# Weight-split work moved to ScalarE and GpSimd, PSUM bank plan for the second block's up projection, and reordering of the low-part and transpose steps

A Trainium2 kernel in raw Bass, reviewed for correctness before it was run.

## The reference

~~~python
import numpy as np
import jax
import jax.numpy as jnp
def _softmax(x, axis=-1):
    return jax.nn.softmax(x, axis=axis)
def _gelu(x):
    return jax.nn.gelu(x, approximate=True)
def _silu(x):
    return jax.nn.silu(x)
def _sigmoid(x):
    return jax.nn.sigmoid(x)
def _layernorm(x, axis=-1, eps=1e-05):
    m = jnp.mean(x, axis=axis, keepdims=True)
    v = jnp.var(x, axis=axis, keepdims=True)
    return (x - m) / jnp.sqrt(v + eps)
def _scatter_add(tgt, idx, src, axis=0):
    return tgt.at[idx].add(src)
def _segment_sum(src, seg, n):
    return jax.ops.segment_sum(src, seg, n)
kernel_name = 'mk_cond_resid_d2_seqx_r8_7426c0'
def setup_inputs(seed: int=0):
    np.random.seed(seed)
    _w = jnp.asarray
    def _rec_inputs():
        import jax
        import jax.numpy as jnp
        _rk = jax.random.key(seed)
        x = -0.000125 + 0.9999 * jax.random.normal(jax.random.fold_in(_rk, 1), (64, 32, 512), jnp.float32)
        _lenS = 32 - jax.random.randint(jax.random.fold_in(_rk, 7), (64,), 0, max(1, 32 // 4) + 1, jnp.int32)
        _lenS2 = 32 - jax.random.randint(jax.random.fold_in(_rk, 8), (64,), 0, max(1, 32 // 4) + 1, jnp.int32)
        itok_B_0_7 = jax.random.randint(jax.random.fold_in(_rk, 11), (64,), 0, 8, jnp.int32)
        itok_B_4_50 = jax.random.randint(jax.random.fold_in(_rk, 12), (64,), 4, 51, jnp.int32)
        return (x, itok_B_0_7, itok_B_4_50)
    x, itok_B_0_7, itok_B_4_50 = _rec_inputs()
    def _L0_cond_setup():
        import jax, jax.numpy as jnp
        import numpy as np
        TOP_K = 2
        LANG_BIAS = 5.0
        SCALING = 32.0 / 16.0
        LANGUAGE_PAD_ID = -1
        key = jax.random.key(seed)
        ks = jax.random.split(key, 6)
        B, T, D, O, E, R = (4, 256, 512, 512, 8, 16)
        x = jax.random.normal(ks[0], (B, T, D), dtype=jnp.float32)
        language_ids = jax.random.randint(ks[1], (B,), 0, E).astype(jnp.int64)
        W = jax.random.normal(ks[2], (O, D), dtype=jnp.float32) * (1.0 / np.sqrt(D))
        Wr = jax.random.normal(ks[3], (E, D), dtype=jnp.float32) * (1.0 / np.sqrt(D))
        A = jax.random.normal(ks[4], (E, R, D), dtype=jnp.float32) * (1.0 / np.sqrt(D))
        Bm = jax.random.normal(ks[5], (O, R), dtype=jnp.float32) * 0.0
        Bm = jnp.broadcast_to(Bm, (E, O, R)) + jax.random.normal(ks[5], (E, O, R), dtype=jnp.float32) * 0.02
        return {'x': x, 'language_ids': language_ids, 'W': W, 'Wr': Wr, 'A': A, 'B': Bm}
    _L0_cond_all = _L0_cond_setup()
    _L0_cond_in = {k: v for k, v in _L0_cond_all.items() if k in ('W', 'Wr', 'A', 'B')}
    del _L0_cond_all
    def _L1_cond_setup():
        import jax, jax.numpy as jnp
        import numpy as np
        RANK = 16
        ALPHA = 16.0
        SCALING = ALPHA / RANK
        key = jax.random.key(seed)
        k1, k2, k3, k4 = jax.random.split(key, 4)
        batch, n_tok, d_in, d_out, n_adapters, rank = (8, 256, 512, 512, 64, RANK)
        x = jax.random.normal(k1, (batch, n_tok, d_in), dtype=jnp.float32)
        A = jax.random.normal(k2, (n_adapters, d_out, rank), dtype=jnp.float32) * 0.02
        B = jax.random.normal(k3, (n_adapters, rank, d_in), dtype=jnp.float32)
        adapter_ids = jax.random.randint(k4, (batch,), 0, n_adapters, dtype=jnp.int32)
        return {'x': x, 'A': A, 'B': B, 'adapter_ids': adapter_ids}
    _L1_cond_all = _L1_cond_setup()
    _L1_cond_in = {k: v for k, v in _L1_cond_all.items() if k in ('A', 'B')}
    del _L1_cond_all
    return {'x': x, 'itok_B_0_7': itok_B_0_7, 'itok_B_4_50': itok_B_4_50, 'L0_cond_W': _L0_cond_in['W'], 'L0_cond_Wr': _L0_cond_in['Wr'], 'L0_cond_A': _L0_cond_in['A'], 'L0_cond_B': _L0_cond_in['B'], 'L1_cond_A': _L1_cond_in['A'], 'L1_cond_B': _L1_cond_in['B']}
def reference(x, itok_B_0_7, itok_B_4_50, L0_cond_W, L0_cond_Wr, L0_cond_A, L0_cond_B, L1_cond_A, L1_cond_B):
    import jax
    import jax.numpy as jnp
    def _L0_cond_ref(x, language_ids, W, Wr, A, B):
        import jax, jax.numpy as jnp
        import numpy as np
        TOP_K = 2
        LANG_BIAS = 5.0
        SCALING = 32.0 / 16.0
        LANGUAGE_PAD_ID = -1
        base = jnp.einsum('btd,od->bto', x, W)
        E = Wr.shape[0]
        logits = jnp.einsum('btd,ed->bte', x.astype(jnp.float32), Wr.astype(jnp.float32))
        expert_targets = language_ids
        valid = expert_targets >= 0
        tgt = jnp.where(valid, expert_targets, 0)
        bias = jax.nn.one_hot(tgt, E, dtype=logits.dtype) * LANG_BIAS
        bias = jnp.where(valid[:, None], bias, 0.0)
        logits = logits + bias[:, None, :]
        topw, topi = jax.lax.top_k(logits, TOP_K)
        weights = jax.nn.softmax(topw, axis=-1)
        gates = jnp.sum(jax.nn.one_hot(topi, E, dtype=weights.dtype) * weights[..., None], axis=-2)
        gates = gates.astype(x.dtype)
        h = jnp.einsum('btd,erd->bter', x, A)
        lora_out = jnp.einsum('bter,bte,eor->bto', h, gates, B)
        return base + SCALING * lora_out
    def _L1_cond_ref(x, A, B, adapter_ids):
        import jax, jax.numpy as jnp
        import numpy as np
        RANK = 16
        ALPHA = 16.0
        SCALING = ALPHA / RANK
        B_req = B[adapter_ids]
        A_req = A[adapter_ids]
        Bx = jnp.einsum('bni,bri->bnr', x, B_req)
        out = jnp.einsum('bnr,bor->bno', Bx, A_req)
        return out * SCALING
    x = x + _L0_cond_ref(x, itok_B_0_7, L0_cond_W, L0_cond_Wr, L0_cond_A, L0_cond_B)
    x = x + _L1_cond_ref(x, L1_cond_A, L1_cond_B, itok_B_4_50)
    return x
_drawn_inputs = setup_inputs
def setup_inputs(seed=0):
    import zlib
    import numpy as np
    out = dict(_drawn_inputs(seed))
    spreads = {}
    factors = {'L0_cond_Wr': 5.082}
    for name, (base, spread) in spreads.items():
        noise = np.random.default_rng([zlib.crc32(name.encode()), seed]).standard_normal(out[name].shape)
        drawn = base * np.exp(spread * noise) if base else spread * noise
        out[name] = jnp.asarray(drawn.astype(out[name].dtype))
    for name, factor in factors.items():
        out[name] = (out[name] * factor).astype(out[name].dtype)
    return out
~~~

## The kernel before

This version passed the check below.

~~~python
from contextlib import ExitStack
import concourse.bass as bass
from concourse import mybir
P = 128
F32 = mybir.dt.float32
F32R = mybir.dt.float32r
BF16 = mybir.dt.bfloat16
I32 = mybir.dt.int32
U32 = mybir.dt.uint32
ALU = mybir.AluOpType
ACT = mybir.ActivationFunctionType
LANG_BIAS = 5.0
SCALING0 = 32.0 / 16.0
WARM = 10
def two_block_kernel(nc, x, adapter_id, language_id, w, aw, b0, table, out, *, tokens_per_batch, experts,
                     rank, adapters):
    _, NB, K, TB = x.shape
    D = K * P
    AWN = aw.shape[2]
    H = experts * rank
    TILES = TB // P
    BPG = P // rank
    GT = BPG * tokens_per_batch
    GPB = TB // GT
    NG = NB * GPB
    assert H == P and GPB == 2 and K == 4 and TILES == 4 and 2 * AWN <= 512
    SLOTS = 2 * GPB
    with ExitStack() as ctx:
        def sb(name, shape, dt=F32):
            return ctx.enter_context(nc.sbuf_tensor(name, shape, dt))
        def psum(name):
            return ctx.enter_context(nc.psum_tensor(name, [P, 512], F32))
        def sem(name):
            return ctx.enter_context(nc.semaphore(name))
        xs = sb("xs", [P, NB, K, TB])
        x_hi, x_lo = sb("x_hi", [P, 2, K, TB], F32R), sb("x_lo", [P, 2, K, TB], F32R)
        x1_hi, x1_lo = sb("x1_hi", [P, K, TB], F32R), sb("x1_lo", [P, K, TB], F32R)
        ws = sb("ws", [P, K, K, P])
        w_hi, w_lo = sb("w_hi", [P, K, K, P], F32R), sb("w_lo", [P, K, K, P], F32R)
        aws = sb("aws", [P, K, AWN])
        aw_hl = sb("aw_hl", [P, K, 2, AWN], F32R)
        b0s = sb("b0s", [P, D])
        b0_hi, b0_lo = sb("b0_hi", [P, D], F32R), sb("b0_lo", [P, D], F32R)
        rows = sb("rows", [P, SLOTS, 2, D])
        a1_hi, a1_lo = sb("a1_hi", [P, SLOTS, D], F32R), sb("a1_lo", [P, SLOTS, D], F32R)
        bt_hi, bt_lo = sb("bt_hi", [P, GPB, K, P], F32R), sb("bt_lo", [P, GPB, K, P], F32R)
        aw_rest = sb("aw_rest", [P, 2, AWN])
        hw = sb("hw", [P, TILES, AWN])
        logits = sb("logits", [P, TILES, experts])
        top = sb("top", [P, TILES, 8])
        top_at = sb("top_at", [P, TILES, 8], U32)
        gap = sb("gap", [P, TILES])
        gap_exp = sb("gap_exp", [P, TILES])
        denom = sb("denom", [P, TILES])
        inv = sb("inv", [P, TILES])
        weight = sb("weight", [P, TILES, 2])
        picked = sb("picked", [P, TILES, 2, experts])
        picked_w = sb("picked_w", [P, TILES, 2, experts])
        gate = sb("gate", [P, TILES, experts])
        gated = sb("gated", [P, TILES, H])
        gt_hi, gt_lo = sb("gt_hi", [P, TB], F32R), sb("gt_lo", [P, TB], F32R)
        down = sb("down", [P, GPB, GT])
        down_hi, down_lo = sb("down_hi", [P, GPB, GT], F32R), sb("down_lo", [P, GPB, GT], F32R)
        zeros = sb("zeros", [P, 512], BF16)
        table_warm = sb("table_warm", [P, 1])
        ident = sb("ident", [P, P])
        own_batch = sb("own_batch", [P, BPG])
        expert_no = sb("expert_no", [P, experts])
        part_no = sb("part_no", [P, 1], I32)
        rank_no = sb("rank_no", [P, 1], I32)
        adapter_ids = sb("adapter_ids", [P, NG], I32)
        wrap = sb("wrap", [P, NG], I32)
        wrapped = sb("wrapped", [P, NG], I32)
        clamped = sb("clamped", [P, NG], I32)
        row_at = sb("row_at", [P, NG], I32)
        language_ids = sb("language_ids", [P, NB, TILES], I32)
        is_language = sb("is_language", [P, NB, TILES, experts])
        bias = sb("bias", [P, NB, TILES, experts])
        main = [psum(f"main{i}") for i in range(4)]
        aw_ps = [psum(f"aw_ps{i}") for i in range(2)]
        side = [psum(f"side{i}") for i in range(2)]
        adapter_loaded, language_loaded = sem("adapter_loaded"), sem("language_loaded")
        x0_loaded = [sem(f"x0_loaded{c}") for c in range(K)]
        x_loaded = [None] + [sem(f"x_loaded{t}") for t in range(1, NB)]
        w_loaded = [sem(f"w_loaded{c}") for c in range(K)]
        aw_loaded, b0_loaded = sem("aw_loaded"), sem("b0_loaded")
        rows_loaded = [sem(f"rows_loaded{g}") for g in range(NG)]
        stored = sem("stored")
        const_step, const_ready = sem("const_step"), sem("const_ready")
        x_lo_ready, a1_lo_ready = sem("x_lo_ready"), sem("a1_lo_ready")
        w_hi_ready, aw_hi_ready, b0_hi_ready = sem("w_hi_ready"), sem("aw_hi_ready"), sem("b0_hi_ready")
        x_hi_ready, a1_hi_ready, x1_hi_ready = sem("x_hi_ready"), sem("a1_hi_ready"), sem("x1_hi_ready")
        bt_hi_ready, gt_hi_ready, down_hi_ready = sem("bt_hi_ready"), sem("gt_hi_ready"), sem("down_hi_ready")
        rest_ready, exp_ready = sem("rest_ready"), sem("exp_ready")
        zeros_ready = sem("zeros_ready")
        w_lo_ready, aw_lo_ready, b0_lo_ready = sem("w_lo_ready"), sem("aw_lo_ready"), sem("b0_lo_ready")
        x0_lo_ready, x1_ready, x1_lo_ready = sem("x0_lo_ready"), sem("x1_ready"), sem("x1_lo_ready")
        bt_lo_ready, gt_lo_ready = sem("bt_lo_ready"), sem("gt_lo_ready")
        down_ready, down_lo_ready = sem("down_ready"), sem("down_lo_ready")
        hw_ready, gap_ready, gated_ready = sem("hw_ready"), sem("gap_ready"), sem("gated_ready")
        x2_ready, row_at_ready = sem("x2_ready"), sem("row_at_ready")
        vector_step = sem("vector_step")
        aw_done, base_done, lora_done = sem("aw_done"), sem("base_done"), sem("lora_done")
        gt_done, bt_done, down_done, up_done = sem("gt_done"), sem("bt_done"), sem("down_done"), sem("up_done")
        def up_bank(t, c):
            return (1, 2, 3, 1)[c] if t < NB - 2 else (0, 1, 2, 0)[c]
        last_banks = main + aw_ps + side
        block = ctx.enter_context(nc.Block())
        @block.sync
        def _(sp):
            sp.dma_start(adapter_ids[:], adapter_id).then_inc(adapter_loaded, 16)
            for c in range(K):
                sp.dma_start(xs[:, 0, c, :], x[:, 0, c, :]).then_inc(x0_loaded[c], 16)
            sp.dma_start(aws[:], aw).then_inc(aw_loaded, 16)
            sp.dma_start(ws[:, 1], w[:, 1]).then_inc(w_loaded[1], 16)
            sp.dma_start(language_ids[:], language_id.rearrange("p (t j) -> p t j", t=NB)).then_inc(language_loaded, 16)
            sp.dma_start(ws[:, 2], w[:, 2]).then_inc(w_loaded[2], 16)
            sp.dma_start(b0s[:], b0).then_inc(b0_loaded, 16)
            sp.dma_start(ws[:, 3], w[:, 3]).then_inc(w_loaded[3], 16)
            sp.wait_ge(x_hi_ready, K)
            sp.dma_start(xs[:, 1], x[:, 1]).then_inc(x_loaded[1], 16)
            for t in range(2, NB):
                sp.wait_ge(base_done, t)
                sp.dma_start(xs[:, t], x[:, t]).then_inc(x_loaded[t], 16)
            for t in range(NB - 1):
                for c in range(K):
                    sp.wait_ge(x2_ready, t * K + c + 1)
                    sp.dma_start(out[:, t, c, :], xs[:, t, c, :]).then_inc(stored, 16)
            for i in range(GPB * K):
                g, c = divmod(i, K)
                n = slice(g * GT, (g + 1) * GT)
                sp.wait_ge(x2_ready, (NB - 1) * K + i + 1)
                sp.dma_start(out[:, NB - 1, c, n], xs[:, NB - 1, c, n]).then_inc(stored, 16)
            sp.wait_ge(stored, 16 * (K * (NB - 1) + GPB * K))
        @block.gpsimd
        def _(pool):
            nc.gpsimd.iota(part_no[:], [[0, 1]], base=0, channel_multiplier=1).then_inc(const_ready, 1)
            nc.gpsimd.iota(expert_no[:], [[1, experts]], base=0, channel_multiplier=0,
                           allow_small_or_imprecise_dtypes=True).then_inc(const_ready, 1)
            nc.gpsimd.memset(ident[:], 0.0).then_inc(const_step, 1)
            nc.gpsimd.memset(own_batch[:], 1.0).then_inc(const_step, 1)
            pool.wait_ge(const_step, 2)
            nc.gpsimd.affine_select(out=ident[:], in_=ident[:], compare_op=ALU.not_equal, fill=1.0, base=0,
                                    pattern=[[-1, P]], channel_multiplier=1).then_inc(const_ready, 1)
            nc.gpsimd.affine_select(out=own_batch[:], in_=own_batch[:], compare_op=ALU.is_ge, fill=0.0, base=0,
                                    pattern=[[-rank, BPG]], channel_multiplier=1).then_inc(const_step, 1)
            pool.wait_ge(const_step, 3)
            nc.gpsimd.affine_select(out=own_batch[:], in_=own_batch[:], compare_op=ALU.is_ge, fill=0.0,
                                    base=rank - 1, pattern=[[rank, BPG]],
                                    channel_multiplier=-1).then_inc(const_ready, 1)
            def gather(g):
                if g >= SLOTS:
                    pool.wait_ge(a1_hi_ready, g - SLOTS + 1)
                    pool.wait_ge(a1_lo_ready, g - SLOTS + 1)
                    pool.wait_ge(bt_done, g - SLOTS + 1)
                nc.gpsimd.indirect_dma_start(
                    rows[:, g % SLOTS].rearrange("p a d -> p (a d)"), None, table,
                    bass.IndirectOffsetOnAxis(ap=row_at[:, g:g + 1], axis=0)).then_inc(rows_loaded[g], 16)
            def split_a1(g):
                pool.wait_ge(a1_hi_ready, g + 1)
                if g >= SLOTS:
                    pool.wait_ge(up_done, K * (g // GPB - 1))
                s = g % SLOTS
                nc.gpsimd.tensor_tensor(a1_lo[:, s], rows[:, s, 1], a1_hi[:, s].bitcast(F32),
                                        ALU.subtract).then_inc(a1_lo_ready, 1)
            pool.wait_ge(row_at_ready, 1)
            pool.wait_ge(x_hi_ready, 1)
            for g in range(GPB):
                gather(g)
            pool.wait_ge(x_hi_ready, K + 1)
            for g in range(GPB, SLOTS):
                gather(g)
            for t in range(1, NB + 1):
                if t < NB:
                    for c in range(K):
                        pool.wait_ge(x_hi_ready, t * K + c + 1)
                        if t >= 2 and c == 0:
                            pool.wait_ge(base_done, (t - 1) * K)
                        nc.gpsimd.tensor_tensor(x_lo[:, t % 2, c], xs[:, t, c], x_hi[:, t % 2, c].bitcast(F32),
                                                ALU.subtract).then_inc(x_lo_ready, 1)
                for g in range((t - 1) * GPB, t * GPB):
                    split_a1(g)
                    if g >= 1 and g - 1 + SLOTS < NG:
                        gather(g - 1 + SLOTS)
        @block.scalar
        def _(act):
            act.dma_start(ws[:, 0], w[:, 0]).then_inc(w_loaded[0], 16)
            act.wait_ge(zeros_ready, 1)
            nc.scalar.activation(table_warm[:], zeros[:, 0:1], ACT.Exp)
            def round_hi(dst, src, ready):
                nc.scalar.activation(dst, src, ACT.Copy).then_inc(ready, 1)
            def x_half(t, c):
                if t == 0:
                    act.wait_ge(x0_loaded[c], 16)
                elif c == 0:
                    act.wait_ge(x_loaded[t], 16)
                    if t >= 2:
                        act.wait_ge(base_done, (t - 1) * K)
                round_hi(x_hi[:, t % 2, c], xs[:, t, c], x_hi_ready)
            def a1_half(g):
                act.wait_ge(rows_loaded[g], 16)
                if g >= SLOTS:
                    act.wait_ge(up_done, K * (g // GPB - 1))
                round_hi(a1_hi[:, g % SLOTS], rows[:, g % SLOTS, 1], a1_hi_ready)
            def copy_rest(u, j):
                n = u * TILES + j
                act.wait_ge(aw_done, n + 1)
                if n >= 2:
                    act.wait_ge(hw_ready, n - 1)
                nc.scalar.activation(aw_rest[:, n % 2], aw_ps[n % 2][:, AWN:2 * AWN], ACT.Copy).then_inc(rest_ready, 1)
            def exp_gap(u):
                act.wait_ge(gap_ready, u + 1)
                nc.scalar.activation(gap_exp[:], gap[:], ACT.Exp).then_inc(exp_ready, 1)
            def gt_half(u):
                act.wait_ge(gt_done, u + 1)
                if u >= 1:
                    act.wait_ge(lora_done, u * K)
                round_hi(gt_hi[:], side[1][:], gt_hi_ready)
            def bt_half(g):
                act.wait_ge(bt_done, g + 1)
                if g >= GPB:
                    act.wait_ge(down_done, g - GPB + 1)
                round_hi(bt_hi[:, g % GPB].rearrange("p k m -> p (k m)"), side[g % 2][:], bt_hi_ready)
            def x1_half(t, c):
                act.wait_ge(x1_ready, t * K + c + 1)
                if t >= 1:
                    act.wait_ge(down_done, t * GPB)
                round_hi(x1_hi[:, c], xs[:, t, c], x1_hi_ready)
            def down_half(g):
                act.wait_ge(down_ready, g + 1)
                if g >= GPB:
                    act.wait_ge(up_done, K * (g // GPB))
                round_hi(down_hi[:, g % GPB], down[:, g % GPB], down_hi_ready)
            for c in range(K):
                x_half(0, c)
            act.wait_ge(aw_loaded, 16)
            round_hi(aw_hl[:, :, 0], aws[:], aw_hi_ready)
            for j in range(TILES):
                copy_rest(0, j)
            act.wait_ge(b0_loaded, 16)
            round_hi(b0_hi[:], b0s[:], b0_hi_ready)
            exp_gap(0)
            gt_half(0)
            for c in range(K):
                x_half(1, c)
            for c in range(K):
                x1_half(0, c)
            for g in range(GPB):
                bt_half(g)
            for g in range(GPB):
                a1_half(g)
            for t in range(NB):
                more = t + 1 < NB
                if more:
                    for j in range(TILES):
                        copy_rest(t + 1, j)
                    exp_gap(t + 1)
                for g in range(t * GPB, (t + 1) * GPB):
                    down_half(g)
                if more:
                    gt_half(t + 1)
                    a1_half((t + 1) * GPB)
                    if t + 2 < NB:
                        for c in range(K):
                            x_half(t + 2, c)
                    x1_half(t + 1, 0)
                    bt_half((t + 1) * GPB)
                    a1_half((t + 1) * GPB + 1)
                    x1_half(t + 1, 1)
                    bt_half((t + 1) * GPB + 1)
                    x1_half(t + 1, 2)
                    x1_half(t + 1, 3)
        @block.vector
        def _(dve):
            steps = [0]
            def then_wait(instruction):
                steps[0] += 1
                instruction.then_inc(vector_step, 1)
                dve.wait_ge(vector_step, steps[0])
            def split_lo(dst, src, hi, ready):
                nc.vector.tensor_tensor(dst, src, hi.bitcast(F32), ALU.subtract).then_inc(ready, 1)
            def split_w(c):
                dve.wait_ge(w_loaded[c], 16)
                nc.vector.tensor_copy(w_hi[:, c], ws[:, c]).then_inc(w_hi_ready, 1)
                dve.wait_ge(w_hi_ready, c + 1)
                split_lo(w_lo[:, c], ws[:, c], w_hi[:, c], w_lo_ready)
            def add_rest(u, j):
                n = u * TILES + j
                dve.wait_ge(rest_ready, n + 1)
                nc.vector.tensor_tensor(hw[:, j], aw_ps[n % 2][:, 0:AWN], aw_rest[:, n % 2],
                                        ALU.add).then_inc(hw_ready, 1)
            def top_two(u):
                dve.wait_ge(hw_ready, (u + 1) * TILES)
                then_wait(nc.vector.tensor_tensor(logits[:], hw[:, :, H:AWN], bias[:, u], ALU.add))
                for j in range(TILES):
                    last = nc.vector.max(top[:, j], logits[:, j])
                then_wait(last)
                nc.vector.tensor_tensor(gap[:], top[:, :, 1], top[:, :, 0], ALU.subtract).then_inc(gap_ready, 1)
                for j in range(TILES):
                    last = nc.vector.max_index(top_at[:, j], top[:, j], logits[:, j])
                then_wait(last)
            def gate_h(u):
                dve.wait_ge(exp_ready, u + 1)
                then_wait(nc.vector.tensor_scalar(denom[:], gap_exp[:], 1.0, None, ALU.add))
                then_wait(nc.vector.reciprocal(inv[:], denom[:]))
                nc.vector.tensor_scalar(weight[:, :, 0], inv[:], SCALING0, None, ALU.mult)
                then_wait(nc.vector.scalar_tensor_tensor(weight[:, :, 1], gap_exp[:], SCALING0, inv[:],
                                                         ALU.mult, ALU.mult))
                then_wait(nc.vector.tensor_tensor(
                    picked_w[:], picked[:], weight[:].unsqueeze(3).broadcast_to([P, TILES, 2, experts]), ALU.mult))
                then_wait(nc.vector.tensor_tensor(gate[:], picked_w[:, :, 0], picked_w[:, :, 1], ALU.add))
                if u >= 1:
                    dve.wait_ge(gt_done, u)
                nc.vector.tensor_tensor(
                    gated[:].rearrange("p j (e r) -> p j e r", e=experts),
                    hw[:, :, 0:H].rearrange("p j (e r) -> p j e r", e=experts),
                    gate[:].unsqueeze(3).broadcast_to([P, TILES, experts, rank]), ALU.mult).then_inc(gated_ready, 1)
            def pick():
                then_wait(nc.vector.tensor_tensor(
                    picked[:], top_at[:, :, 0:2].unsqueeze(3).broadcast_to([P, TILES, 2, experts]),
                    expert_no[:].unsqueeze(1).unsqueeze(1).broadcast_to([P, TILES, 2, experts]), ALU.is_equal))
            def add_x1(t, c):
                dve.wait_ge(lora_done, t * K + c + 1)
                nc.vector.tensor_tensor(xs[:, t, c], main[c][:], xs[:, t, c], ALU.add).then_inc(x1_ready, 1)
            def x1_rest(t, c):
                dve.wait_ge(x1_hi_ready, t * K + c + 1)
                split_lo(x1_lo[:, c], xs[:, t, c], x1_hi[:, c], x1_lo_ready)
            def mask_down(g):
                dve.wait_ge(down_done, g + 1)
                nc.vector.tensor_tensor(
                    down[:, g % GPB].rearrange("p (b n) -> p b n", b=BPG),
                    side[g % 2][:, 0:GT].rearrange("p (b n) -> p b n", b=BPG),
                    own_batch[:].unsqueeze(2).broadcast_to([P, BPG, tokens_per_batch]),
                    ALU.mult).then_inc(down_ready, 1)
            def down_rest(g):
                dve.wait_ge(down_hi_ready, g + 1)
                split_lo(down_lo[:, g % GPB], down[:, g % GPB], down_hi[:, g % GPB], down_lo_ready)
            def gt_rest(u):
                dve.wait_ge(gt_hi_ready, u + 1)
                split_lo(gt_lo[:], side[1][:], gt_hi[:], gt_lo_ready)
            def bt_rest(g):
                dve.wait_ge(bt_hi_ready, g + 1)
                split_lo(bt_lo[:, g % GPB].rearrange("p k m -> p (k m)"), side[g % 2][:],
                         bt_hi[:, g % GPB].rearrange("p k m -> p (k m)"), bt_lo_ready)
            def add_x2_last(s, c):
                n = slice(s * GT, (s + 1) * GT)
                dve.wait_ge(up_done, (NB - 1) * K + s * K + c + 1)
                nc.vector.tensor_tensor(xs[:, NB - 1, c, n], last_banks[s * K + c][:, 0:GT], xs[:, NB - 1, c, n],
                                        ALU.add).then_inc(x2_ready, 1)
            def add_x2(t, c):
                dve.wait_ge(up_done, t * K + c + 1)
                nc.vector.tensor_tensor(xs[:, t, c], main[up_bank(t, c)][:], xs[:, t, c],
                                        ALU.add).then_inc(x2_ready, 1)
            nc.vector.memset(zeros[:], 0.0).then_inc(zeros_ready, 1)
            dve.wait_ge(const_ready, 2)
            dve.wait_ge(adapter_loaded, 16)
            then_wait(nc.vector.tensor_scalar(rank_no[:], part_no[:], rank - 1, None, ALU.bitwise_and))
            then_wait(nc.vector.tensor_scalar(wrap[:], adapter_ids[:], 0.0, float(adapters), ALU.is_lt, ALU.mult))
            then_wait(nc.vector.tensor_tensor(wrapped[:], wrap[:], adapter_ids[:], ALU.add))
            then_wait(nc.vector.tensor_scalar(clamped[:], wrapped[:], 0.0, float(adapters - 1), ALU.max, ALU.min))
            nc.vector.scalar_tensor_tensor(row_at[:], clamped[:], float(rank), rank_no[:].broadcast_to([P, NG]),
                                           ALU.mult, ALU.add).then_inc(row_at_ready, 1)
            split_w(0)
            for c in range(K):
                dve.wait_ge(x_hi_ready, c + 1)
                split_lo(x_lo[:, 0, c], xs[:, 0, c], x_hi[:, 0, c], x0_lo_ready)
            dve.wait_ge(aw_hi_ready, 1)
            split_lo(aw_hl[:, :, 1], aws[:], aw_hl[:, :, 0], aw_lo_ready)
            dve.wait_ge(language_loaded, 16)
            then_wait(nc.vector.tensor_tensor(
                is_language[:].rearrange("p t j e -> p (t j) e"),
                language_ids[:].rearrange("p t j -> p (t j)").unsqueeze(2).broadcast_to([P, NB * TILES, experts]),
                expert_no[:].unsqueeze(1).broadcast_to([P, NB * TILES, experts]), ALU.is_equal))
            then_wait(nc.vector.tensor_scalar(bias[:], is_language[:], LANG_BIAS, None, ALU.mult))
            split_w(1)
            for j in range(TILES):
                add_rest(0, j)
            dve.wait_ge(b0_hi_ready, 1)
            split_lo(b0_lo[:], b0s[:], b0_hi[:], b0_lo_ready)
            top_two(0)
            pick()
            gate_h(0)
            split_w(2)
            split_w(3)
            gt_rest(0)
            dve.wait_ge(const_ready, 4)
            for c in range(K):
                add_x1(0, c)
                x1_rest(0, c)
            for g in range(GPB):
                bt_rest(g)
            for t in range(NB):
                more = t + 1 < NB
                if more:
                    for j in range(TILES):
                        add_rest(t + 1, j)
                    top_two(t + 1)
                    pick()
                    gate_h(t + 1)
                groups = range(t * GPB, (t + 1) * GPB)
                for g in groups:
                    mask_down(g)
                    if not more:
                        down_rest(g)
                if more:
                    for g in groups:
                        down_rest(g)
                if more:
                    gt_rest(t + 1)
                    if t < NB - 2:
                        for c in range(K):
                            add_x2(t, c)
                    for c in range(K):
                        add_x1(t + 1, c)
                        x1_rest(t + 1, c)
                        if c < GPB:
                            bt_rest((t + 1) * GPB + c)
                    if t == NB - 2:
                        for c in range(K):
                            add_x2(t, c)
                else:
                    for i in range(GPB * K):
                        add_x2_last(*divmod(i, K))
        @block.tensor
        def _(pe):
            def three(out_ap, terms):
                for i, (lhsT, rhs) in enumerate(terms):
                    last = nc.tensor.matmul(out_ap, lhsT, rhs, start=(i == 0), stop=(i == len(terms) - 1))
                return last
            def base(t, c):
                s = t % 2
                pe.wait_ge(w_hi_ready, c + 1)
                if t >= 1:
                    if c == 0:
                        pe.wait_ge(x1_ready, (t - 1) * K + 1)
                    elif t == NB - 1:
                        pe.wait_ge(x1_ready, (t - 1) * K + c + 1)
                    else:
                        pe.wait_ge(x2_ready, (t - 1) * K + (K if c == 1 else c))
                for k in range(K):
                    if t == 0 and c == 0:
                        pe.wait_ge(x_hi_ready, k + 1)
                    nc.tensor.matmul(main[c][:], w_hi[:, c, k], x_hi[:, s, k], start=(k == 0), stop=False)
                pe.wait_ge(w_lo_ready, c + 1)
                for k in range(K):
                    nc.tensor.matmul(main[c][:], w_lo[:, c, k], x_hi[:, s, k], start=False, stop=False)
                for k in range(K):
                    if t == 0 and c == 0:
                        pe.wait_ge(x0_lo_ready, k + 1)
                    last = nc.tensor.matmul(main[c][:], w_hi[:, c, k], x_lo[:, s, k], start=False, stop=False)
                last.then_inc(base_done, 1)
            def lora(t, c):
                if c == 0:
                    pe.wait_ge(gt_hi_ready, t + 1)
                    pe.wait_ge(gt_lo_ready, t + 1)
                    pe.wait_ge(b0_hi_ready, 1)
                    pe.wait_ge(b0_lo_ready, 1)
                m = slice(c * P, (c + 1) * P)
                nc.tensor.matmul(main[c][:], b0_hi[:, m], gt_hi[:], start=False, stop=False)
                nc.tensor.matmul(main[c][:], b0_lo[:, m], gt_hi[:], start=False, stop=False)
                nc.tensor.matmul(main[c][:], b0_hi[:, m], gt_lo[:], start=False, stop=True).then_inc(lora_done, 1)
            def aw_tiles(u):
                s = u % 2
                pe.wait_ge(aw_hi_ready, 1)
                pe.wait_ge(aw_lo_ready, 1)
                if u >= 1:
                    pe.wait_ge(x_hi_ready, (u + 1) * K)
                    pe.wait_ge(x_lo_ready, u * K)
                for j in range(TILES):
                    n = u * TILES + j
                    if n >= 2:
                        pe.wait_ge(hw_ready, n - 1)
                    m = slice(j * P, (j + 1) * P)
                    for k in range(K):
                        nc.tensor.matmul(aw_ps[n % 2][:, 0:2 * AWN], x_hi[:, s, k, m],
                                         aw_hl[:, k].rearrange("p h n -> p (h n)"), start=(k == 0), stop=False)
                        last = nc.tensor.matmul(aw_ps[n % 2][:, 0:AWN], x_lo[:, s, k, m], aw_hl[:, k, 0],
                                                start=False, stop=(k == K - 1))
                    last.then_inc(aw_done, 1)
            def gt_transposes(u):
                pe.wait_ge(gated_ready, u + 1)
                if u == 0:
                    pe.wait_ge(const_ready, 3)
                else:
                    pe.wait_ge(down_ready, u * GPB)
                for j in range(TILES):
                    last = nc.tensor.transpose(side[1][:, j * P:(j + 1) * P], gated[:, j], ident[:])
                last.then_inc(gt_done, 1)
            def bt_transposes(g):
                pe.wait_ge(rows_loaded[g], 16)
                if g % 2 == 1:
                    pe.wait_ge(gt_lo_ready, g // 2 + 1)
                elif g >= 2:
                    pe.wait_ge(down_ready, g - 1)
                for k in range(K):
                    last = nc.tensor.transpose(side[g % 2][:, k * P:(k + 1) * P],
                                               rows[:, g % SLOTS, 0, k * P:(k + 1) * P], ident[:])
                last.then_inc(bt_done, 1)
            def down_group(g):
                t, s = g // GPB, g % GPB
                n = slice(s * GT, (s + 1) * GT)
                pe.wait_ge(bt_hi_ready, g + 1)
                pe.wait_ge(bt_lo_ready, g + 1)
                terms = []
                for k in range(K):
                    terms += [(bt_hi[:, s, k], x1_hi[:, k, n]), (bt_lo[:, s, k], x1_hi[:, k, n]),
                              (bt_hi[:, s, k], x1_lo[:, k, n])]
                pe.wait_ge(x1_hi_ready, (t + 1) * K)
                pe.wait_ge(x1_lo_ready, (t + 1) * K)
                three(side[g % 2][:, 0:GT], terms).then_inc(down_done, 1)
            def up(t, c):
                bank = main[up_bank(t, c)]
                if c < K - 1:
                    pe.wait_ge(x1_ready, t * K + c + 2 if t < NB - 2 else (t + 1) * K + c + 1)
                else:
                    pe.wait_ge(x2_ready, t * K + 1)
                m = slice(c * P, (c + 1) * P)
                for g in range(t * GPB, (t + 1) * GPB):
                    s, a = g % GPB, g % SLOTS
                    if c == 0:
                        pe.wait_ge(a1_lo_ready, g + 1)
                        pe.wait_ge(down_lo_ready, g + 1)
                    last = three(bank[:, s * GT:(s + 1) * GT],
                                 [(a1_hi[:, a, m], down_hi[:, s]), (a1_lo[:, a, m], down_hi[:, s]),
                                  (a1_hi[:, a, m], down_lo[:, s])])
                last.then_inc(up_done, 1)
            def up_last(s, c):
                g, m = (NB - 1) * GPB + s, slice(c * P, (c + 1) * P)
                if c == 0:
                    pe.wait_ge(a1_lo_ready, g + 1)
                    pe.wait_ge(down_lo_ready, g + 1)
                    pe.wait_ge(x2_ready, (NB - 1) * K)
                three(last_banks[s * K + c][:, 0:GT],
                      [(a1_hi[:, g % SLOTS, m], down_hi[:, s]), (a1_lo[:, g % SLOTS, m], down_hi[:, s]),
                       (a1_hi[:, g % SLOTS, m], down_lo[:, s])]).then_inc(up_done, 1)
            pe.wait_ge(zeros_ready, 1)
            for _ in range(WARM):
                nc.tensor.matmul(side[0][:], zeros[:, 0:P], zeros[:], start=True, stop=True)
            base(0, 0)
            aw_tiles(0)
            base(0, 1)
            base(0, 2)
            gt_transposes(0)
            base(0, 3)
            for c in range(K):
                lora(0, c)
            for g in range(GPB):
                bt_transposes(g)
            for t in range(NB - 1):
                aw_tiles(t + 1)
                for g in range(t * GPB, (t + 1) * GPB):
                    down_group(g)
                base(t + 1, 0)
                gt_transposes(t + 1)
                if t < NB - 2:
                    for c in range(K):
                        up(t, c)
                    lora(t + 1, 0)
                bt_transposes((t + 1) * GPB)
                base(t + 1, 1)
                if t == NB - 2:
                    lora(t + 1, 0)
                lora(t + 1, 1)
                bt_transposes((t + 1) * GPB + 1)
                for c in range(2, K):
                    base(t + 1, c)
                    lora(t + 1, c)
            for c in range(K):
                up(NB - 2, c)
            for g in range((NB - 1) * GPB, NG):
                down_group(g)
            for i in range(GPB * K):
                up_last(*divmod(i, K))
def kernel(x, itok_B_0_7, itok_B_4_50, L0_cond_W, L0_cond_Wr, L0_cond_A, L0_cond_B, L1_cond_A, L1_cond_B):
    import numpy as np
    import concourse.bacc as bacc
    from concourse.bass_utils import run_bass_kernel_spmd
    x, w, wr, a0, b0, a1, b1 = (np.asarray(v) for v in (
        x, L0_cond_W, L0_cond_Wr, L0_cond_A, L0_cond_B, L1_cond_A, L1_cond_B))
    adapter, language = np.asarray(itok_B_4_50), np.asarray(itok_B_0_7)
    B, T, D = x.shape
    E, R, _ = a0.shape
    NA = a1.shape[0]
    K, TB = D // P, 512
    NB = B * T // TB
    arrays = {
        "x_t": x.reshape(NB, TB, K, P).transpose(3, 0, 2, 1),
        "adapter_id": np.repeat(adapter.reshape(-1, P // R).T, R, axis=0),
        "language_id": np.repeat(language.reshape(-1, P // T).T, T, axis=0),
        "w_t": w.reshape(K, P, K, P).transpose(3, 0, 2, 1),
        "aw_t": np.concatenate([a0.reshape(E * R, D), wr]).T.reshape(K, P, -1).transpose(1, 0, 2),
        "b0_t": b0.transpose(0, 2, 1).reshape(E * R, D),
        "table": np.concatenate([b1.reshape(NA * R, D), a1.transpose(0, 2, 1).reshape(NA * R, D)], axis=1),
    }
    arrays = {k: np.ascontiguousarray(v) for k, v in arrays.items()}
    nc = bacc.Bacc("TRN2", target_bir_lowering=False, num_devices=1)
    aps = [nc.dram_tensor(k, v.shape, mybir.dt.from_np(v.dtype), kind="ExternalInput").ap() for k, v in arrays.items()]
    out = nc.dram_tensor("out_t", arrays["x_t"].shape, F32, kind="ExternalOutput").ap()
    two_block_kernel(nc, *aps, out, tokens_per_batch=T, experts=E, rank=R, adapters=NA)
    r = run_bass_kernel_spmd(nc, [arrays], core_ids=[0])
    return r.results[0]["out_t"].transpose(1, 3, 2, 0).reshape(B, T, D)
~~~

## The change

The change takes load off VectorE. ScalarE now rounds weight blocks 1 to 3, GpSimd forms their low parts, and VectorE keeps only block 0 under semaphores of its own. The up projection gets four distinct PSUM banks per trip, borrowing `side[0]` in the early trips and using all of `main` in the trip with `t == NB - 2`, so no bank has to be drained twice within one projection. The `B` transposes and the last `x1` low part move later, so that they fill gaps instead of delaying the chain.

~~~diff
--- before.py
+++ after.py
@@ -86,25 +86,24 @@
         aw_loaded, b0_loaded = sem("aw_loaded"), sem("b0_loaded")
         rows_loaded = [sem(f"rows_loaded{g}") for g in range(NG)]
         stored = sem("stored")
         const_step, const_ready = sem("const_step"), sem("const_ready")
-        x_lo_ready, a1_lo_ready = sem("x_lo_ready"), sem("a1_lo_ready")
+        x_lo_ready, a1_lo_ready, w_lo_ready = sem("x_lo_ready"), sem("a1_lo_ready"), sem("w_lo_ready")
         w_hi_ready, aw_hi_ready, b0_hi_ready = sem("w_hi_ready"), sem("aw_hi_ready"), sem("b0_hi_ready")
         x_hi_ready, a1_hi_ready, x1_hi_ready = sem("x_hi_ready"), sem("a1_hi_ready"), sem("x1_hi_ready")
         bt_hi_ready, gt_hi_ready, down_hi_ready = sem("bt_hi_ready"), sem("gt_hi_ready"), sem("down_hi_ready")
         rest_ready, exp_ready = sem("rest_ready"), sem("exp_ready")
-        zeros_ready = sem("zeros_ready")
-        w_lo_ready, aw_lo_ready, b0_lo_ready = sem("w_lo_ready"), sem("aw_lo_ready"), sem("b0_lo_ready")
+        zeros_ready, w0_hi_ready, w0_lo_ready = sem("zeros_ready"), sem("w0_hi_ready"), sem("w0_lo_ready")
+        aw_lo_ready, b0_lo_ready = sem("aw_lo_ready"), sem("b0_lo_ready")
         x0_lo_ready, x1_ready, x1_lo_ready = sem("x0_lo_ready"), sem("x1_ready"), sem("x1_lo_ready")
         bt_lo_ready, gt_lo_ready = sem("bt_lo_ready"), sem("gt_lo_ready")
         down_ready, down_lo_ready = sem("down_ready"), sem("down_lo_ready")
         hw_ready, gap_ready, gated_ready = sem("hw_ready"), sem("gap_ready"), sem("gated_ready")
         x2_ready, row_at_ready = sem("x2_ready"), sem("row_at_ready")
         vector_step = sem("vector_step")
         aw_done, base_done, lora_done = sem("aw_done"), sem("base_done"), sem("lora_done")
         gt_done, bt_done, down_done, up_done = sem("gt_done"), sem("bt_done"), sem("down_done"), sem("up_done")
-        def up_bank(t, c):
-            return (1, 2, 3, 1)[c] if t < NB - 2 else (0, 1, 2, 0)[c]
+        up_bank = [main[1:] + side[:1]] * (NB - 2) + [main]
         last_banks = main + aw_ps + side
         block = ctx.enter_context(nc.Block())
         @block.sync
         def _(sp):
@@ -166,19 +165,23 @@
             pool.wait_ge(row_at_ready, 1)
             pool.wait_ge(x_hi_ready, 1)
             for g in range(GPB):
                 gather(g)
-            pool.wait_ge(x_hi_ready, K + 1)
-            for g in range(GPB, SLOTS):
-                gather(g)
+            for c in range(1, K):
+                pool.wait_ge(w_hi_ready, c)
+                nc.gpsimd.tensor_tensor(w_lo[:, c], ws[:, c], w_hi[:, c].bitcast(F32),
+                                        ALU.subtract).then_inc(w_lo_ready, 1)
             for t in range(1, NB + 1):
                 if t < NB:
                     for c in range(K):
                         pool.wait_ge(x_hi_ready, t * K + c + 1)
                         if t >= 2 and c == 0:
                             pool.wait_ge(base_done, (t - 1) * K)
                         nc.gpsimd.tensor_tensor(x_lo[:, t % 2, c], xs[:, t, c], x_hi[:, t % 2, c].bitcast(F32),
                                                 ALU.subtract).then_inc(x_lo_ready, 1)
+                if t == 1:
+                    for g in range(GPB, SLOTS):
+                        gather(g)
                 for g in range((t - 1) * GPB, t * GPB):
                     split_a1(g)
                     if g >= 1 and g - 1 + SLOTS < NG:
                         gather(g - 1 + SLOTS)
@@ -188,8 +191,11 @@
             act.wait_ge(zeros_ready, 1)
             nc.scalar.activation(table_warm[:], zeros[:, 0:1], ACT.Exp)
             def round_hi(dst, src, ready):
                 nc.scalar.activation(dst, src, ACT.Copy).then_inc(ready, 1)
+            def w_half(c):
+                act.wait_ge(w_loaded[c], 16)
+                round_hi(w_hi[:, c], ws[:, c], w_hi_ready)
             def x_half(t, c):
                 if t == 0:
                     act.wait_ge(x0_loaded[c], 16)
                 elif c == 0:
@@ -234,8 +240,10 @@
             for c in range(K):
                 x_half(0, c)
             act.wait_ge(aw_loaded, 16)
             round_hi(aw_hl[:, :, 0], aws[:], aw_hi_ready)
+            for c in range(1, K):
+                w_half(c)
             for j in range(TILES):
                 copy_rest(0, j)
             act.wait_ge(b0_loaded, 16)
             round_hi(b0_hi[:], b0s[:], b0_hi_ready)
@@ -263,13 +271,13 @@
                     if t + 2 < NB:
                         for c in range(K):
                             x_half(t + 2, c)
                     x1_half(t + 1, 0)
-                    bt_half((t + 1) * GPB)
                     a1_half((t + 1) * GPB + 1)
                     x1_half(t + 1, 1)
+                    bt_half((t + 1) * GPB)
+                    x1_half(t + 1, 2)
                     bt_half((t + 1) * GPB + 1)
-                    x1_half(t + 1, 2)
                     x1_half(t + 1, 3)
         @block.vector
         def _(dve):
             steps = [0]
@@ -278,13 +286,8 @@
                 instruction.then_inc(vector_step, 1)
                 dve.wait_ge(vector_step, steps[0])
             def split_lo(dst, src, hi, ready):
                 nc.vector.tensor_tensor(dst, src, hi.bitcast(F32), ALU.subtract).then_inc(ready, 1)
-            def split_w(c):
-                dve.wait_ge(w_loaded[c], 16)
-                nc.vector.tensor_copy(w_hi[:, c], ws[:, c]).then_inc(w_hi_ready, 1)
-                dve.wait_ge(w_hi_ready, c + 1)
-                split_lo(w_lo[:, c], ws[:, c], w_hi[:, c], w_lo_ready)
             def add_rest(u, j):
                 n = u * TILES + j
                 dve.wait_ge(rest_ready, n + 1)
                 nc.vector.tensor_tensor(hw[:, j], aw_ps[n % 2][:, 0:AWN], aw_rest[:, n % 2],
@@ -348,9 +351,9 @@
                 nc.vector.tensor_tensor(xs[:, NB - 1, c, n], last_banks[s * K + c][:, 0:GT], xs[:, NB - 1, c, n],
                                         ALU.add).then_inc(x2_ready, 1)
             def add_x2(t, c):
                 dve.wait_ge(up_done, t * K + c + 1)
-                nc.vector.tensor_tensor(xs[:, t, c], main[up_bank(t, c)][:], xs[:, t, c],
+                nc.vector.tensor_tensor(xs[:, t, c], up_bank[t][c][:], xs[:, t, c],
                                         ALU.add).then_inc(x2_ready, 1)
             nc.vector.memset(zeros[:], 0.0).then_inc(zeros_ready, 1)
             dve.wait_ge(const_ready, 2)
             dve.wait_ge(adapter_loaded, 16)
@@ -359,9 +362,12 @@
             then_wait(nc.vector.tensor_tensor(wrapped[:], wrap[:], adapter_ids[:], ALU.add))
             then_wait(nc.vector.tensor_scalar(clamped[:], wrapped[:], 0.0, float(adapters - 1), ALU.max, ALU.min))
             nc.vector.scalar_tensor_tensor(row_at[:], clamped[:], float(rank), rank_no[:].broadcast_to([P, NG]),
                                            ALU.mult, ALU.add).then_inc(row_at_ready, 1)
-            split_w(0)
+            dve.wait_ge(w_loaded[0], 16)
+            nc.vector.tensor_copy(w_hi[:, 0], ws[:, 0]).then_inc(w0_hi_ready, 1)
+            dve.wait_ge(w0_hi_ready, 1)
+            split_lo(w_lo[:, 0], ws[:, 0], w_hi[:, 0], w0_lo_ready)
             for c in range(K):
                 dve.wait_ge(x_hi_ready, c + 1)
                 split_lo(x_lo[:, 0, c], xs[:, 0, c], x_hi[:, 0, c], x0_lo_ready)
             dve.wait_ge(aw_hi_ready, 1)
@@ -371,30 +377,30 @@
                 is_language[:].rearrange("p t j e -> p (t j) e"),
                 language_ids[:].rearrange("p t j -> p (t j)").unsqueeze(2).broadcast_to([P, NB * TILES, experts]),
                 expert_no[:].unsqueeze(1).broadcast_to([P, NB * TILES, experts]), ALU.is_equal))
             then_wait(nc.vector.tensor_scalar(bias[:], is_language[:], LANG_BIAS, None, ALU.mult))
-            split_w(1)
             for j in range(TILES):
                 add_rest(0, j)
             dve.wait_ge(b0_hi_ready, 1)
             split_lo(b0_lo[:], b0s[:], b0_hi[:], b0_lo_ready)
             top_two(0)
             pick()
             gate_h(0)
-            split_w(2)
-            split_w(3)
             gt_rest(0)
             dve.wait_ge(const_ready, 4)
-            for c in range(K):
+            add_x1(0, 0)
+            for c in range(1, K):
                 add_x1(0, c)
-                x1_rest(0, c)
+                x1_rest(0, c - 1)
             for g in range(GPB):
                 bt_rest(g)
             for t in range(NB):
                 more = t + 1 < NB
                 if more:
                     for j in range(TILES):
                         add_rest(t + 1, j)
+                        if j == 0:
+                            x1_rest(t, K - 1)
                     top_two(t + 1)
                     pick()
                     gate_h(t + 1)
                 groups = range(t * GPB, (t + 1) * GPB)
@@ -411,12 +417,14 @@
                         for c in range(K):
                             add_x2(t, c)
                     for c in range(K):
                         add_x1(t + 1, c)
-                        x1_rest(t + 1, c)
-                        if c < GPB:
-                            bt_rest((t + 1) * GPB + c)
+                        if c < K - 1:
+                            x1_rest(t + 1, c)
+                        if 1 <= c <= GPB:
+                            bt_rest((t + 1) * GPB + c - 1)
                     if t == NB - 2:
+                        x1_rest(t + 1, K - 1)
                         for c in range(K):
                             add_x2(t, c)
                 else:
                     for i in range(GPB * K):
@@ -428,21 +436,27 @@
                     last = nc.tensor.matmul(out_ap, lhsT, rhs, start=(i == 0), stop=(i == len(terms) - 1))
                 return last
             def base(t, c):
                 s = t % 2
-                pe.wait_ge(w_hi_ready, c + 1)
+                if c == 0:
+                    pe.wait_ge(w0_hi_ready, 1)
+                else:
+                    pe.wait_ge(w_hi_ready, c)
                 if t >= 1:
                     if c == 0:
                         pe.wait_ge(x1_ready, (t - 1) * K + 1)
                     elif t == NB - 1:
                         pe.wait_ge(x1_ready, (t - 1) * K + c + 1)
                     else:
-                        pe.wait_ge(x2_ready, (t - 1) * K + (K if c == 1 else c))
+                        pe.wait_ge(x2_ready, (t - 1) * K + c)
                 for k in range(K):
                     if t == 0 and c == 0:
                         pe.wait_ge(x_hi_ready, k + 1)
                     nc.tensor.matmul(main[c][:], w_hi[:, c, k], x_hi[:, s, k], start=(k == 0), stop=False)
-                pe.wait_ge(w_lo_ready, c + 1)
+                if c == 0:
+                    pe.wait_ge(w0_lo_ready, 1)
+                else:
+                    pe.wait_ge(w_lo_ready, c)
                 for k in range(K):
                     nc.tensor.matmul(main[c][:], w_lo[:, c, k], x_hi[:, s, k], start=False, stop=False)
                 for k in range(K):
                     if t == 0 and c == 0:
@@ -489,10 +503,12 @@
             def bt_transposes(g):
                 pe.wait_ge(rows_loaded[g], 16)
                 if g % 2 == 1:
                     pe.wait_ge(gt_lo_ready, g // 2 + 1)
-                elif g >= 2:
+                elif g == (NB - 1) * GPB:
                     pe.wait_ge(down_ready, g - 1)
+                elif g >= GPB:
+                    pe.wait_ge(x2_ready, g // GPB * K)
                 for k in range(K):
                     last = nc.tensor.transpose(side[g % 2][:, k * P:(k + 1) * P],
                                                rows[:, g % SLOTS, 0, k * P:(k + 1) * P], ident[:])
                 last.then_inc(bt_done, 1)
@@ -508,13 +524,13 @@
                 pe.wait_ge(x1_hi_ready, (t + 1) * K)
                 pe.wait_ge(x1_lo_ready, (t + 1) * K)
                 three(side[g % 2][:, 0:GT], terms).then_inc(down_done, 1)
             def up(t, c):
-                bank = main[up_bank(t, c)]
-                if c < K - 1:
-                    pe.wait_ge(x1_ready, t * K + c + 2 if t < NB - 2 else (t + 1) * K + c + 1)
-                else:
-                    pe.wait_ge(x2_ready, t * K + 1)
+                bank = up_bank[t][c]
+                if t == NB - 2:
+                    pe.wait_ge(x1_ready, (t + 1) * K + c + 1)
+                elif c < K - 1:
+                    pe.wait_ge(x1_ready, t * K + c + 2)
                 m = slice(c * P, (c + 1) * P)
                 for g in range(t * GPB, (t + 1) * GPB):
                     s, a = g % GPB, g % SLOTS
                     if c == 0:
@@ -555,17 +571,17 @@
                 if t < NB - 2:
                     for c in range(K):
                         up(t, c)
                     lora(t + 1, 0)
-                bt_transposes((t + 1) * GPB)
                 base(t + 1, 1)
                 if t == NB - 2:
                     lora(t + 1, 0)
-                lora(t + 1, 1)
-                bt_transposes((t + 1) * GPB + 1)
-                for c in range(2, K):
-                    base(t + 1, c)
+                for c in range(1, K):
+                    if c > 1:
+                        base(t + 1, c)
                     lora(t + 1, c)
+                    if c <= GPB:
+                        bt_transposes((t + 1) * GPB + c - 1)
             for c in range(K):
                 up(NB - 2, c)
             for g in range((NB - 1) * GPB, NG):
                 down_group(g)
~~~

## The check

The check is the build for the chip, then a run in the instruction-level simulator with its race detector on. The run must end, and the outputs must be finite and agree with the reference within bounds. The ways it can end:

A. it passes
B. a data race: two accesses to the same memory (SBUF, PSUM or DRAM) that nothing orders, a PSUM bank conflict among them
C. a semaphore race: a wait that different increments can meet, or an increment or clear that is not ordered with a wait and can change what the wait sees
D. deadlock or hang: instructions wait on each other for ever, whether the build finds the cycle, the simulator stops, or the run times out
E. NaN or inf turns up in an output or on the way
F. wrong values: finite, but they differ from the reference by more than the check allows
G. a read of memory that was never written or still holds another tile's data, or an access out of bounds
H. the build refuses the kernel: no space, an operand or instruction that the hardware rules do not allow, or a check of the builder such as low-precision accumulation
I. the chip stops the program with an error

## The review, before the run

Sizes: `NB`=4, `K`=4, `GPB`=2, `NG`=8, `SLOTS`=4, `GT`=256.

**`side[0]`, the riskiest reuse.** `up_bank` is `[main1, main2, main3, side0]` for t=0 and 1, and `main` for t=2. `up(t, 3)` now has no wait of its own when t<2.
- The earlier reader of `side[0]` is `mask_down(2t)`. `gt_transposes(t+1)` runs first on the PE with `pe.wait_ge(down_ready, u * GPB)`, and `up(t, 0)` waits on `down_lo_ready` for both groups. The read is over.
- The next writer is `bt_transposes(2(t+1))`. It waits `x2_ready, g // GPB * K`: 4 for g=2 and 8 for g=4, which is exactly `add_x2(t, 3)`.
- For g=6, `up(2)` does not use `side[0]`. The last reader is `mask_down(4)`, and `down_ready >= 5` covers it.

**`main` banks.**
- `base(t, c)` for t=1,2 and c>=1 waits `x2_ready >= (t-1)*K + c`. `main[c]` held `up(t-1, c-1)`, whose reader makes exactly that count. The old special case for c=1 is rightly gone, since `main[1]` is used once.
- `base(3, c)` needs only `add_x1(2, c)`, because `up(2)` comes later. Its wait is `x1_ready >= 8+c+1`.
- `up(t, c)` for t<2 and c<3 writes `main[c+1]` after `x1_ready >= 4t+c+2`.
- `up(2, c)` writes `main[c]` after `x1_ready >= 12+c+1`.
- `up_last` still waits `x2_ready >= 12`.

**Weight semaphores.** Each has one producer: `w_hi_ready` ScalarE (1..3), `w_lo_ready` GpSimd (1..3), `w0_hi_ready` and `w0_lo_ready` VectorE. `base` waits for count `c` when c>=1, which matches. GpSimd's read of `ws` is ordered through ScalarE's `w_loaded[c]` wait, as its `x_lo` reads already were.

**Deferred `x1_rest(t, 3)`.**
- It runs after `add_rest(t+1, 0)` for t=0..2 and explicitly for t=3, so `x1_lo_ready` still gains four per trip in order.
- `down_group` waits for `(t+1)*K` only after all of `aw_tiles(t+1)`, which needs no `x1_lo`. ScalarE issues `x1_half(t, 3)` before `copy_rest(t+1, 0)`. There is no cycle.
- `x1_half(t+1, 3)` waits `down_done`, which implies the old `x1_hi` and `x1_lo` were read. `add_x2(t, 3)` overwrites `xs` only after `up_done`, later still.

**Deadlock over `x2_ready` and `bt`.**
- `bt_transposes(2)` needs `x2_ready >= 4`. All of `up(0, *)` precedes it on the PE, and VectorE does `add_x2(0, 0..3)` before `add_x1(1, *)`, so neither waits on the other.
- ScalarE order is x1_0, a1, x1_1, bt even, x1_2, bt odd, x1_3. VectorE consumes in that order, and the PE issues each transpose after `lora` 1 and 2. This is consistent.

**Gathers.**
- `gather(2)` and `gather(3)` now follow the t=1 `x_lo` work, which depends only on early ScalarE work.
- The first consumers, `a1_half(2)` and `bt_transposes(2)`, come in loop trip 0. Reused row slots keep their three waits.
- `rows_loaded[7]` needs `split_a1(4)`, which needs `a1_half(4)` from trip 1 and `up_done >= 4`. Both are available.

**Startup.** `w_half(1..3)` needs only DMAs. The PE first waits for `w_lo_ready` in `base(0, 1..3)`, and GpSimd is blocked before that by its own `const_step`, by `row_at_ready` and `x_hi_ready`, and by `w_hi_ready`.

**Legality and numerics.** GpSimd touches SBUF only, respecting the Trainium skill's PSUM page. It already wrote F32R with `tensor_tensor`, and ScalarE already wrote F32R by `Copy`. The low part is the difference from whatever high part was stored, so changing the rounding engine is harmless. `up` writes both 256-column halves in turn with closed groups, so clearing the bank's written-bits loses nothing. SBUF and PSUM sizes do not change, and there are only two more semaphores.

The place that deserves least trust is `up(t, 3)` on `side[0]`, because its safety rests on waits in other functions. Those waits hold.

Chances: A 91%, B 3%, C 1%, D 2%, E 0.5%, F 1%, G 0.5%, H 0.5%, I 0.5%.
Forecast: A

## The result

The version passed the check.

## Which parts matter

Each of these was run through the same check:

- the change without its part at lines 415 to 444 (from `x1_rest(t + 1, c)`) of the kernel before: failed with a data race ("RaceCondition: Single-core race (core 0) / READ(w_hi) without proper synchronization with prior op WRITE(w_hi) which is DVE instruction #7, but this READ is only synchronized with DVE instructions through #1. / Prior Instruction I-441 : DVE TensorCopy wait:S[w_loaded0]>=16 out=[dt.float32r@w_hi_set:[[2048, 128], [1, 512]]] in=[dt.float32@ws_set:[[2048, 128], [1, 512]]]  update:S[w0_hi_ready]++1")

## Why

**Weight blocks.** This is the place a run decides.
- VectorE still writes `w_hi[:, 0]`, but now signals `w0_hi_ready`. `w_hi_ready` now counts only ScalarE's `w_half(1..3)`.
- `base` follows with `pe.wait_ge(w0_hi_ready, 1)` for c=0 and `pe.wait_ge(w_hi_ready, c)` otherwise, and the low parts have the same pair of waits. Each semaphore has one producer, so each count names one block.
- In the run that kept the old code at lines 415 to 444, `base(0, 0)` kept `pe.wait_ge(w_hi_ready, c + 1)`. ScalarE's rounding of block 1 can meet that wait.
- The tool then reported `w_hi` read against "DVE instruction #7", with only "#1" ordered. The code agrees: VectorE issues the `zeros` memset, three `tensor_scalar`s, one `tensor_tensor`, one `scalar_tensor_tensor`, and then the `tensor_copy` as the seventh. Of VectorE's instructions, the PE had waited only for the memset, through `zeros_ready`.
- Those old lines would also ask for `w_hi_ready` 4 in `base(0, 3)`, where only three increments exist, so it would hang (not run).

**Order of `bt` and `x1`.** ScalarE now does `x1_half(t + 1, 1)` before `bt_half((t + 1) * GPB)`, so VectorE must do `add_x1(t + 1, 1)` before the matching `bt_rest`. The line `if 1 <= c <= GPB:` gives that.
- Suppose the old `if c < GPB` had stayed. In trip t=0, VectorE has `bt_rest(2)` before `add_x1(1, 1)`, and ScalarE has `x1_half(1, 1)` before `bt_half(2)`.
- VectorE would then wait in `bt_rest(2)` for `bt_hi_ready` 3, held by `bt_half(2)`. ScalarE would wait in `x1_half(1, 1)` for `x1_ready` 6, held by `add_x1(1, 1)`. That is a cycle.
- The left-out part contained these lines too, but the race was reported first. This hang is read from the code (not run).

**`side[0]` as fourth bank of `up`, t<2.**
- Before the write: `mask_down` of both groups precedes `down_rest`, and `up(t, 0)` waits on `down_lo_ready` for both.
- After the write: `bt_transposes` waits `pe.wait_ge(x2_ready, g // GPB * K)`. That is 4 for g=2 and 8 for g=4, the counts of `add_x2(0, 3)` and `add_x2(1, 3)`.
- Keeping the old `down_ready` wait there would let the transpose overwrite `side[0]` before `add_x2(t, 3)` had read it (not run).

**`main` banks.** For t=1 and 2, `base(t, c)` with c>=1 waits `x2_ready >= (t - 1) * K + c`. `main[c]` held `up(t-1, c-1)`, and its reader `add_x2(t-1, c-1)` raises the count to exactly that. For t=3 the `x1_ready` waits apply, because `up(2)` comes after all of `base(3)`.

**Deferred `x1_rest(t, K - 1)`.** It runs once for each block t: after `add_rest(t + 1, 0)` for t=0..2, and explicitly, at the end of loop trip 2, for t=3. `x1_lo_ready` therefore still reaches `(t + 1) * K` for `down_group`. `add_x2(t, 3)` waits for `up_done`, which the PE raises only after `down_group` has waited for that `x1_lo_ready` count, so `x1_rest(t, K - 1)` still sees `x1` in `xs`.

**Numbers.** Each low part is the source minus the stored high part, so moving a rounding to another engine keeps the pair consistent.

**Not settled.** The one partial run removes the VectorE order and the `base` waits together and shows only its first failure. No run isolates `side[0]`, the gather order or the deferral. For those, the passing run and the reading of the code are the evidence.

## On a chip

The pass shows ordering and values in the simulator only. The Trainium skill's PSUM page says two engines on one bank and quadrant at once give a collision error and wrong data, so the `side[0]` and `main` waits must hold at chip timing too. The order traced above comes from semaphore waits and not from timing, but no chip run is shown. Nothing shown tests whether ScalarE's rounding to `F32R` behaves on a chip as VectorE's did.

## The review in hindsight

The forecast of a pass was right. The step the partial run bears out is "Weight semaphores. Each has one producer", followed by the match of `base`'s counts to it. With the old waits put back, the tool reports an unordered read of exactly that buffer, `w_hi`.

The review placed least trust in `up(t, 3)` on `side[0]` and closed it with `down_lo_ready` before the write and `x2_ready` 4 and 8 after it. Those lines support the argument, but no run tests that place alone.

The interleaving of ScalarE, VectorE and the PE over `bt` and `x1` was settled with "VectorE consumes in that order", which is correct. The review did not say how tight it is: the old `if c < GPB` against ScalarE's new order closes a two-engine cycle. That is an omission in explanation and does not affect the verdict.

## What to carry to other kernels

When part of a buffer's production moves to another engine, check every consumer wait for which producer its count now names. A wait kept from the old counting can be met by another block's increment, as the run with the old `base` waits showed by a race on `w_hi`. When a PSUM bank takes on a new use, find the waits that cover every earlier read of it, on each engine that reads it, and the wait that holds back the next write until the new use has been read. The Trainium skill's PSUM page gives the cost where the two accesses then meet in time: a collision error, mostly with wrong data read. Where they do not meet, a write that comes too early simply replaces data not yet read.
